# Moving the triangular solve's multiplier copies to the Scalar engine and the norm clamp to GpSimd, with a reordered Vector step

A Trainium2 kernel in raw Bass, reviewed for correctness before it was run.

## The reference

~~~python
import numpy as np
import jax
import jax.numpy as jnp
def _softmax(x, axis=-1):
    return jax.nn.softmax(x, axis=axis)
def _gelu(x):
    return jax.nn.gelu(x, approximate=True)
def _silu(x):
    return jax.nn.silu(x)
def _sigmoid(x):
    return jax.nn.sigmoid(x)
def _layernorm(x, axis=-1, eps=1e-05):
    m = jnp.mean(x, axis=axis, keepdims=True)
    v = jnp.var(x, axis=axis, keepdims=True)
    return (x - m) / jnp.sqrt(v + eps)
def _scatter_add(tgt, idx, src, axis=0):
    return tgt.at[idx].add(src)
def _segment_sum(src, seg, n):
    return jax.ops.segment_sum(src, seg, n)
kernel_name = 'mk_sandwich_d1_jaxref_r2_46a774'
def setup_inputs(seed: int=0):
    np.random.seed(seed)
    _w = jnp.asarray
    def _L0_attn_setup():
        import jax, jax.numpy as jnp
        import numpy as np
        from jax import lax
        B, T, D, H = (4, 2048, 512, 16)
        d = D // H
        key = jax.random.key(seed)
        k0, k1, k2, k3, k4 = jax.random.split(key, 5)
        s = 1.0 / np.sqrt(D)
        x = jax.random.normal(k0, (B, T, D), dtype=jnp.float32)
        Wv = jax.random.normal(k1, (D, D), dtype=jnp.float32) * s
        Wo = jax.random.normal(k2, (D, D), dtype=jnp.float32) * s
        Wg = jax.random.normal(k3, (H, D), dtype=jnp.float32) * s
        Wb = jax.random.normal(k4, (H, D), dtype=jnp.float32) * s
        return {'x': x, 'Wv': Wv, 'Wo': Wo, 'Wg': Wg, 'Wb': Wb}
    _L0_attn_in = _L0_attn_setup()
    def _L0_ffn_setup():
        import jax, jax.numpy as jnp
        import numpy as np
        LN_EPS = 0.001
        EPS = 1e-05
        QB = 128.0
        def ste_round(x):
            return x + jax.lax.stop_gradient(jnp.round(x) - x)
        key = jax.random.key(seed)
        k1, k2 = jax.random.split(key)
        x = jax.random.normal(k1, (4, 4096, 512), dtype=jnp.float32)
        weight = jax.random.normal(k2, (512, 512), dtype=jnp.float32) * 0.02
        ln_gamma = jnp.ones((512,), dtype=jnp.float32)
        ln_beta = jnp.zeros((512,), dtype=jnp.float32)
        return {'x': x, 'weight': weight, 'ln_gamma': ln_gamma, 'ln_beta': ln_beta}
    _L0_ffn_in = _L0_ffn_setup()
    _d = {'L0_attn_x': _L0_attn_in['x'], 'L0_attn_Wv': _L0_attn_in['Wv'], 'L0_attn_Wo': _L0_attn_in['Wo'], 'L0_attn_Wg': _L0_attn_in['Wg'], 'L0_attn_Wb': _L0_attn_in['Wb'], 'L0_ffn_weight': _L0_ffn_in['weight'], 'L0_ffn_ln_gamma': _L0_ffn_in['ln_gamma'], 'L0_ffn_ln_beta': _L0_ffn_in['ln_beta']}
    _x0 = _d['L0_attn_x']
    _d['L0_attn_x'] = jax.random.normal(jax.random.fold_in(jax.random.key(seed), 1), (4, 4096, 512), dtype=_x0.dtype)
    del _x0
    return _d
def reference(L0_attn_x, L0_attn_Wv, L0_attn_Wo, L0_attn_Wg, L0_attn_Wb, L0_ffn_weight, L0_ffn_ln_gamma, L0_ffn_ln_beta):
    def _L0_attn_ref(x, Wv, Wo, Wg, Wb):
        import jax, jax.numpy as jnp
        import numpy as np
        from jax import lax
        B, T, D, H = (4, 2048, 512, 16)
        d = D // H
        Bb, Tt, Dd = x.shape
        dd = Dd // H
        rk = x.reshape(Bb, Tt, H, dd)
        rk = rk / jnp.maximum(jnp.linalg.norm(rk, axis=-1, keepdims=True), 1e-12)
        wk = jnp.pad(rk[:, :-1], ((0, 0), (1, 0), (0, 0), (0, 0)))
        v = (x @ Wv.T).reshape(Bb, Tt, H, dd)
        gate = jax.nn.sigmoid(x @ Wg.T)
        beta = jax.nn.sigmoid(x @ Wb.T)
        def step(S, inp):
            rk_t, wk_t, v_t, g_t, b_t = inp
            pred = jnp.einsum('bhk,bhkd->bhd', wk_t, S)
            err = (v_t - pred) * b_t[..., None]
            S = S + wk_t[..., None] * err[..., None, :]
            o = jnp.einsum('bhk,bhkd->bhd', rk_t, S) * g_t[..., None]
            return (S, o)
        to_time = lambda a: jnp.moveaxis(a, 1, 0)
        xs = (to_time(rk), to_time(wk), to_time(v), to_time(gate), to_time(beta))
        S0 = jnp.zeros((Bb, H, dd, dd), x.dtype)
        _, out = lax.scan(step, S0, xs)
        out = jnp.moveaxis(out, 0, 1).reshape(Bb, Tt, Dd)
        return out @ Wo.T
    def _L0_ffn_ref(x, weight, ln_gamma, ln_beta):
        import jax, jax.numpy as jnp
        import numpy as np
        LN_EPS = 0.001
        EPS = 1e-05
        QB = 128.0
        def ste_round(x):
            return x + jax.lax.stop_gradient(jnp.round(x) - x)
        mu = jnp.mean(x, axis=-1, keepdims=True)
        var = jnp.var(x, axis=-1, keepdims=True)
        xn = (x - mu) * jax.lax.rsqrt(var + LN_EPS) * ln_gamma + ln_beta
        beta = jnp.mean(jnp.abs(weight))
        w_q = jnp.clip(ste_round(weight / (beta + EPS)), -1.0, 1.0)
        gamma = jnp.max(jnp.abs(xn))
        xq = jnp.clip(xn * QB / gamma, -QB + EPS, QB - EPS)
        y = jnp.einsum('bsd,du->bsu', xq, w_q)
        return y * (gamma * beta / QB)
    x = L0_attn_x
    x = x + _layernorm(_L0_attn_ref(_layernorm(x, axis=-1), L0_attn_Wv, L0_attn_Wo, L0_attn_Wg, L0_attn_Wb), axis=-1)
    x = x + _layernorm(_L0_ffn_ref(_layernorm(x, axis=-1), L0_ffn_weight, L0_ffn_ln_gamma, L0_ffn_ln_beta), axis=-1)
    return x
_drawn_inputs = setup_inputs
def setup_inputs(seed=0):
    import zlib
    import numpy as np
    out = dict(_drawn_inputs(seed))
    spreads = {'L0_ffn_ln_gamma': (1.0, 0.2), 'L0_ffn_ln_beta': (0.0, 0.1)}
    factors = {}
    for name, (base, spread) in spreads.items():
        noise = np.random.default_rng([zlib.crc32(name.encode()), seed]).standard_normal(out[name].shape)
        drawn = base * np.exp(spread * noise) if base else spread * noise
        out[name] = jnp.asarray(drawn.astype(out[name].dtype))
    for name, factor in factors.items():
        out[name] = (out[name] * factor).astype(out[name].dtype)
    return out
~~~

## The kernel before

This version passed the check below.

Parts that the change does not touch are left out, as marked.

~~~python
from contextlib import ExitStack
import concourse.bass as bass
from concourse import mybir
ALU = mybir.AluOpType
ACT = mybir.ActivationFunctionType
AX_X = mybir.AxisListType.X
F32 = mybir.dt.float32
F16 = mybir.dt.float16
I32 = mybir.dt.int32
RMAX = bass.bass_isa.ReduceOp.max
RADD = bass.bass_isa.ReduceOp.add
P = 128
B, T, D, H = 4, 4096, 512, 16
HD = D // H
C = P // B
KB = D // P
HB = P // HD
NT = T // C
BODY = 8
HALF = C // 2
LN_EPS = 1e-5
FFN_LN_EPS = 1e-3
QB, Q_EPS = 128.0, 1e-5
NORM2_MIN = 1e-24
LN_SHIFT = 40
G = 4
NG = NT // G
PARTS3 = ((0, 0), (0, 1), (1, 0))
def setup(nc, io, k):
    with ExitStack() as ctx:
        def sb(name, shape, dt=F32):
            return ctx.enter_context(nc.sbuf_tensor(name, shape, dt))
        def sem(name):
            return ctx.enter_context(nc.semaphore(name))
# ... lines 35 to 56 left out
        banks = [ctx.enter_context(nc.psum_tensor(f"sbank{i}", [P, D], F32)) for i in range(2)]
# ... lines 58 to 79 left out
        def _(pool):
# ... lines 81 to 106 left out
            pool.wait_ge(attn_s, 2)
            pool.tensor_scalar(k["attn_eps"][:, :], attn_sq[:, :], LN_EPS, None, ALU.mult).then_inc(attn_s, 1)
            pool.wait_ge(attn_s, 3)
        @block.tensor
# ... lines 111 to 130 left out
        def _(act):
# ... lines 132 to 140 left out
            act.wait_ge(turned, len(turns) + 2)
            nc.scalar.activation(k["gb_cols"][:, :], banks[1][:, 0:2 * KB], ACT.Copy).then_inc(rows_s, 1)
            act.wait_ge(rows_s, 1)
        @block.vector
        def _(dve):
# ... lines 146 to 151 left out
            dve.wait_ge(loaded["g"], 32)
            dve.tensor_reduce(top[0:2 * H, 2:3], raw_g[:, :], AX_X, ALU.max, apply_absolute_value=True).then_inc(top_s, 2)
            dve.wait_ge(loaded["f"], 16)
            dve.tensor_reduce(top[:, 3:4], raw["f"][:, :, :].rearrange("p k n -> p (k n)"), AX_X, ALU.add,
                              apply_absolute_value=True).then_inc(top_s, 1)
            dve.wait_ge(all_s, 2)
            dve.tensor_scalar(top_floor[:, :], top_all[:, :], 1e-30, None, ALU.max).then_inc(scale_s, 1)
            dve.wait_ge(scale_s, 1)
            dve.tensor_scalar(pow2[:, :].bitcast(I32), top_floor[:, :].bitcast(I32), 0x7F800000, None,
                              ALU.bitwise_and).then_inc(scale_s, 1)
            dve.wait_ge(scale_s, 2)
            dve.tensor_scalar(unit[:, :], pow2[:, :], 2.0, None, ALU.mult).then_inc(scale_s, 1)
            dve.wait_ge(scale_s, 3)
            dve.reciprocal(down[:, :], unit[:, :]).then_inc(scale_s, 1)
            dve.wait_ge(scale_s, 4)
            dve.tensor_scalar(k["gate_unit"][:, :], unit[:, 2:3], -1.0, None, ALU.mult)
            dve.tensor_scalar(k["w_mean"][:, :], top_all[:, 3:4], 1.0 / (D * D), None, ALU.mult).then_inc(thr_s, 1)
            dve.wait_ge(thr_s, 1)
            dve.tensor_scalar(thr[:, 0:1], k["w_mean"][:, :], Q_EPS, 0.5, ALU.add, ALU.mult).then_inc(thr_s, 1)
            dve.tensor_scalar(thr[:, 1:2], k["w_mean"][:, :], Q_EPS, -0.5, ALU.add, ALU.mult).then_inc(thr_s, 1)
            dve.wait_ge(thr_s, 3)
            dve.tensor_scalar(above[:, :, :], raw["f"][:, :, :], thr[:, 0:1], None, ALU.is_gt).then_inc(cmp_s, 1)
            dve.tensor_scalar(below[:, :, :], raw["f"][:, :, :], thr[:, 1:2], None, ALU.is_lt).then_inc(cmp_s, 1)
            dve.wait_ge(cmp_s, 2)
            dve.tensor_tensor(k["wq"][:, :, :], above[:, :, :], below[:, :, :], ALU.subtract).then_inc(wq_s, 1)
            dve.wait_ge(wq_s, 1)
            dve.tensor_reduce(wq_sum[:, :], k["wq"][:, :, :], AX_X, ALU.add).then_inc(wq_summed, 1)
            dve.wait_ge(wq_summed, 1)
            dve.tensor_scalar(wq_mean[:, :], wq_sum[:, :], -1.0 / D, None, ALU.mult).then_inc(wq_meaned, 1)
            dve.wait_ge(wq_meaned, 1)
            for kb in range(KB):
                dve.tensor_scalar(k["wq"][:, kb, :], k["wq"][:, kb, :], wq_mean[:, kb:kb + 1], None,
                                  ALU.add).then_inc(wq_centred, 1)
            dve.wait_ge(scaled, len(turns) + 1)
            dve.tensor_reduce(wo_sum[:, :], wt["o"][:, :, :], AX_X, ALU.add).then_inc(wo_summed, 1)
            dve.wait_ge(wo_summed, 1)
            dve.tensor_scalar(wo_mean[:, :], wo_sum[:, :], -1.0 / D, None, ALU.mult).then_inc(wo_meaned, 1)
            dve.wait_ge(wo_meaned, 1)
            for kb in range(KB):
                dve.tensor_scalar(wt["o"][:, kb, :], wt["o"][:, kb, :], wo_mean[:, kb:kb + 1], None,
                                  ALU.add).then_inc(wo_centred, 1)
            dve.wait_ge(wo_centred, KB)
            pairs = ((k["wv"], wt["v"]), (k["wo"], wt["o"]), (k["wgb"], wt_g))
# ... lines 195 to 204 left out
LAG_LOAD = 13
LAG_STATS = 12
LAG_VAR = 11
LAG_XHAT = 10
LAG_TURN = 9
LAG_NORM = 8
LAG_V = 7
LAG_GRAM = 6
LAG_KEYS = 1
LAG_PART = -1
LAG_OUT = -2
LAG_Y = -3
LAG_RES = -4
LAG_STATS2 = -5
LAG_Z = -6
LAG_MAX = -7
FIRST, LAST = -LAG_LOAD, NT - 1 - LAG_MAX
def attention(nc, io, k):
    with ExitStack() as ctx:
        def sb(name, shape, dt=F32):
            return ctx.enter_context(nc.sbuf_tensor(name, shape, dt))
        def bank(name):
            return ctx.enter_context(nc.psum_tensor(name, [P, D], F32))
        def sem(name):
            return ctx.enter_context(nc.semaphore(name))
# ... lines 230 to 282 left out
        MULT = 2 * P
# ... lines 284 to 302 left out
        def spread(a):
            return a.unsqueeze(2).to_broadcast([P, H, HD])
        def heads(a):
            return a.rearrange("p (h e) -> p h e", h=H)
        def on(base, step, lag):
            n = times(base, BODY, step + lag)
            return n, (step + lag) % BODY, not isinstance(n, int) or 0 <= n < NT
        def upto(count):
            return min(count, NT) if isinstance(count, int) else count
        def times(base, many, more):
            return more if base is None else base * many + more
        def wait(eng, semaphore, count):
            if not isinstance(count, int) or count > 0:
                eng.wait_ge(semaphore, count)
        def quads(base, step, lag):
            return times(base, BODY // 4, (step + lag) // 4)
        def halves(base, step, lag):
            return times(base, BODY // 2, (step + lag) // 2)
        def eights(base, step, lag):
            return times(base, BODY // 8, (step + lag) // 8)
        def run(step):
            for j in range(FIRST, LAST + 1):
                step(None, j)
        def later(l):
            def at(ring):
                return xt[:, ring % 4, :, :, :].rearrange("p a k (b t) -> p (a k b) t", b=B)
            return (at(l + 3)[:, :, C - 1:C], at(l)[:, :, 0:C - 1],
                    ps_xt.rearrange("p (m t) -> p m t", t=C))
        block = ctx.enter_context(nc.Block())
        def rows(t, base, step, lag):
            return t[:, bass.ds(times(base, BODY * C, (step + lag) * C), C), :]
        def tile(t, ring):
            return t[:, ring, :]
        @block.sync
        def _(sp):
            def step(base, j):
                n, l, live = on(base, j, LAG_LOAD)
                if live:
                    wait(sp, s["xhat_done"], n - 3)
                    wait(sp, s["xhi_done"], n - 3)
                    wait(sp, s["sq_done"], n - 3)
                    wait(sp, s["ln_sums"], n - 3)
                    for b in range(B):
                        sp.dma_start(x_in[C * b:C * b + C, l % 4, :], io["x"][b, C * n:C * n + C, :]).then_inc(x_loaded[l % 4], 16)
# ... lines 347 to 384 left out
            for i in range(4):
                sp.wait_ge(x1_stored[i], 16 * NT // 4)
        @block.gpsimd
        def _(pool):
            pool.memset(state[:, 0, :], 0.0).then_inc(s["state_done"], 1)
            pool.memset(key_bd[:, :, :, :], 0.0).then_inc(s["keybd_zero"], 1)
            pool.memset(kbd[:, :, :, :, :], 0.0).then_inc(s["kbd_zero"], 1)
            pool.memset(gates[:, BODY - 1, :], 0.0).then_inc(s["first_gate"], 1)
            def step(base, j):
                n, l, live = on(base, j, LAG_XHAT)
                if live:
                    wait(pool, s["ln_var"], n + 1)
                    wait(pool, s["sq_done"], n - 1)
                    sc = ln_sc[:, l % 2, :]
                    pool.tensor_tensor(sc[:, 2:3], ln_var[:, l % 2:l % 2 + 1], k["ln_eps"][:, :], ALU.add).then_inc(s["ln_veps"], 1)
                    wait(pool, s["ln_veps"], n + 1)
                    pool.tensor_tensor(sc[:, 0:1], sc[:, 2:3], k["neg_half"][:, :], ALU.pow).then_inc(s["ln_rstd"], 1)
# ... lines 402 to 434 left out
                if live:
                    wait(pool, s["y_var"], n + 1)
                    wait(pool, s["x1_done"], n - 1)
                    sc = y_sc[:, l % 2, :]
                    pool.tensor_tensor(sc[:, 2:3], y_var[:, l % 2:l % 2 + 1], k["attn_eps"][:, :], ALU.add).then_inc(s["y_veps"], 1)
                    wait(pool, s["y_veps"], n + 1)
                    pool.tensor_tensor(sc[:, 0:1], sc[:, 2:3], k["neg_half"][:, :], ALU.pow).then_inc(s["y_rstd"], 1)
# ... lines 442 to 444 left out
                    wait(pool, s["xhi_done"], n + 1)
                    wait(pool, s["xt_psum"], n - 1)
                    pool.tensor_tensor(x_part[:, l % 2, 1, :], x_hat[:, l % 4, :], x_part[:, l % 2, 0, :],
                                       ALU.subtract).then_inc(s["xlo_done"], 1)
                n, l, live = on(base, j, LAG_Z)
                if live:
                    wait(pool, s["z_var"], n + 1)
                    wait(pool, s["z_done"], n - 1)
                    kept = k["z_scale"][:, 2 * n:2 * n + 2]
                    pool.tensor_scalar(z_veps[:, l % 2:l % 2 + 1], z_var[:, l % 2:l % 2 + 1], 1.0 + FFN_LN_EPS, LN_EPS * FFN_LN_EPS,
                                       ALU.mult, ALU.add).then_inc(s["z_veps"], 1)
                    wait(pool, s["z_veps"], n + 1)
                    pool.tensor_tensor(kept[:, 0:1], z_veps[:, l % 2:l % 2 + 1], k["neg_half"][:, :], ALU.pow).then_inc(s["z_rstd"], 1)
                    wait(pool, s["z_rstd"], n + 1)
                    pool.tensor_tensor(kept[:, 1:2], z_mean[:, l % 4, 0:1], kept[:, 0:1], ALU.mult).then_inc(s["z_scale"], 1)
                n, l, live = on(base, j, LAG_NORM)
                if live:
                    y, t = rn0[:, l % 2, :], rn_t[:, :, :]
                    wait(pool, s["rn0_done"], n + 1)
                    pool.tensor_tensor(t[:, 0, :], y, y, ALU.mult).then_inc(s["rn_sq"], 1)
                    wait(pool, s["rn_sq"], n + 1)
                    pool.tensor_tensor(t[:, 1, :], t[:, 0, :], ss[:, l % 2, :], ALU.mult).then_inc(s["rn_half"], 1)
                    wait(pool, s["rn_half"], n + 1)
                    pool.tensor_scalar(t[:, 2, :], t[:, 1, :], -0.5, 1.5, ALU.mult, ALU.add).then_inc(s["rn_three"], 1)
                    wait(pool, s["rn_three"], n + 1)
                    wait(pool, s["key_done"], n - 1)
                    pool.tensor_tensor(rn[:, l % 2, :], t[:, 2, :], y, ALU.mult).then_inc(s["rn_done"], 1)
                n, l, live = on(base, j, LAG_GRAM)
                if live:
                    wait(pool, s["gram_done"], n + 1)
                    wait(pool, s["bmask_done"], n + 1)
                    wait(pool, s["sys_done"], times(base, BODY // 2, (j + LAG_GRAM) // 2))
                    pool.tensor_tensor(m_t[:, :, l % 2, :], gram[:, :, :], b_mask[:, :, :], ALU.mult).then_inc(s["mt_done"], 1)
                n, l, live = on(base, j, LAG_PART)
# ... lines 479 to 483 left out
                n, l, live = on(base, j, 0)
                if live:
                    wait(pool, s["err_done"], n + 1)
                    wait(pool, s["v_done"], n + 1)
                    wait(pool, s["o_done"], n)
                    pool.tensor_tensor(pred[:, :], val[:, l, :], err[:, l % 2, :], ALU.subtract).then_inc(s["pred_done"], 1)
                    wait(pool, s["pred_done"], n + 1)
                    wait(pool, s["ohi_done"], n)
                    wait(pool, s["olo_done"], n)
                    wait(pool, gate_done[l], eights(base, j, 0) * 16 + 16)
                    pool.tensor_tensor(heads(o_g[:, :]), heads(pred[:, :]), spread(gate[:, l, :]),
                                       ALU.mult).then_inc(s["o_done"], 1)
            run(step)
        @block.scalar
        def _(act):
            def step(base, j):
                n, l, live = on(base, j, LAG_STATS)
                if live:
                    act.wait_ge(x_loaded[l % 4], quads(base, j, LAG_STATS) * (16 * B) + 16 * B)
                    wait(act, s["ln_sums"], n)
                    wait(act, s["z_var"], upto(j - 1 + LAG_STATS2 + 1))
                    wait(act, s["ln_mean"], n - 1)
                    nc.scalar.activation(unread["ln", "sum"][:, :], x_in[:, l % 4, :], ACT.Copy,
                                         accum_out=ln_sum[:, l % 2:l % 2 + 1]).then_inc(s["ln_sums"], 1)
                n, l, live = on(base, j, 0)
                if live:
                    wait(act, s["turned_psum"], n + 1)
                    wait(act, s["err_psum"], n)
                    nc.scalar.activation(rhs[:, :], ps_chain[:, :], ACT.Copy).then_inc(s["turned_done"], 1)
                n, l, live = on(base, j, LAG_RES)
                if live:
                    wait(act, s["y_psum"], n + 1)
                    wait(act, s["y_var"], n)
                    wait(act, s["ln_var"], upto(j - 1 + LAG_VAR + 1))
                    wait(act, s["y_veps"], n - 1)
                    nc.scalar.activation(unread["ln", "var"][:, :], ps_y[:, :], ACT.Square, scale=D ** -0.5,
                                         accum_out=y_var[:, l % 2:l % 2 + 1]).then_inc(s["y_var"], 1)
                n, l, live = on(base, j, LAG_STATS2)
                if live:
                    wait(act, s["z_var"], n)
                    wait(act, s["ln_sums"], upto(j + LAG_STATS + 1))
                    wait(act, s["z_mean"], n + 1)
                    wait(act, s["z_veps"], n - 1)
                    nc.scalar.activation(unread["ln", "sum"][:, :], x1[:, l % 4, :], ACT.Square, scale=D ** -0.5, bias=z_mean[:, l % 4, 1:2],
                                         accum_out=z_var[:, l % 2:l % 2 + 1]).then_inc(s["z_var"], 1)
# ... lines 529 to 537 left out
                if live:
# ... lines 539 to 546 left out
                    nc.scalar.activation(x_part[:, l % 2, 0, :], x_in[:, l % 4, :], ACT.Identity,
                                         scale=sc[:, 0:1], bias=sc[:, 1:2]).then_inc(s["xhi_done"], 1)
                    wait(act, s["ss_sum"], n - 1)
                    nc.scalar.activation(x_sq[:, l % 2, :], x_in[:, l % 4, :], ACT.Square,
                                         scale=sc[:, 0:1], bias=sc[:, 1:2]).then_inc(s["sq_done"], 1)
                n, l, live = on(base, j, LAG_PART)
                if live:
                    wait(act, s["o_done"], n + 1)
                    wait(act, s["ot_psum"], n - 1)
                    nc.scalar.activation(o_part[:, l % 2, 0, :], o_g[:, :], ACT.Copy).then_inc(s["ohi_done"], 1)
                n, l, live = on(base, j, LAG_NORM)
                if live:
                    wait(act, s["ss_done"], n + 1)
                    wait(act, s["rn0_done"], n)
                    nc.scalar.activation(ss_ln[:, :], ss[:, l % 2, :], ACT.Ln, scale=float(2 ** LN_SHIFT)).then_inc(s["ln_done"], 1)
                    wait(act, s["ln_done"], n + 1)
                    wait(act, s["rn_done"], n - 1)
                    nc.scalar.activation(rn0[:, l % 2, :], ss_ln[:, :], ACT.Exp, scale=-0.5,
                                         bias=k["rn_bias"][:, 0:1]).then_inc(s["rn0_done"], 1)
                n, l, live = on(base, j, LAG_GRAM)
                if live:
                    wait(act, s["gram_psum"], n + 1)
                    wait(act, s["mt_done"], n)
                    nc.scalar.activation(gram[:, :, :].rearrange("p i h -> p (i h)"), ps_gram[:, :], ACT.Copy).then_inc(s["gram_done"], 1)
                n, l, live = on(base, j, LAG_V)
                if live:
                    wait(act, s["v_psum"], n + 1)
                    wait(act, s["o_done"], n - 7)
                    wait(act, s["rhs_done"], n - 7)
                    nc.scalar.activation(val[:, l, :], ps_v[:, :], ACT.Copy).then_inc(s["v_done"], 1)
                n, l, live = on(base, j, 0)
                if live:
                    wait(act, s["err_psum"], n + 1)
                    wait(act, s["s_psum"], n - 1)
                    wait(act, s["pred_done"], n - 1)
                    nc.scalar.activation(err[:, l % 2, :], ps_chain[:, :], ACT.Copy).then_inc(s["err_done"], 1)
                n, l, live = on(base, j, LAG_TURN)
                if live:
# ... lines 585 to 587 left out
                    nc.scalar.activation(last, src[:, :, 0:1], ACT.Copy)
                    nc.scalar.activation(most, src[:, :, 1:C], ACT.Copy).then_inc(s["xt_done"], 1)
                n, l, live = on(base, j, LAG_V)
                if live:
                    wait(act, s["kt_psum"], n + 1)
                    wait(act, s["gram_psum"], n - 1)
                    nc.scalar.activation(kt[:, l % 2, :, :].rearrange("p k t -> p (k t)"), ps_v[:, :],
                                         ACT.Copy).then_inc(s["kt_done"], 1)
                n, l, live = on(base, j, 0)
                if live:
                    wait(act, s["s_psum"], n + 1)
                    wait(act, s["pred_psum"], n)
                    nc.scalar.activation(state[:, (l + 1) % 2, :], ps_s[:, :], ACT.Copy).then_inc(s["state_done"], 1)
                n, l, live = on(base, j, LAG_OUT)
                if live:
                    wait(act, s["ot_psum"], n + 1)
                    wait(act, s["y_psum"], n - 1)
                    nc.scalar.activation(ot[:, l % 2, :, :, :].rearrange("p a k t -> p (a k t)"), ps_ot[:, :].bitcast(F16),
                                         ACT.Copy).then_inc(s["ot_done"], 1)
                n, l, live = on(base, j, LAG_V)
                if live:
# ... lines 609 to 613 left out
                    wait(act, s["gates_done"], n)
                    nc.scalar.activation(g_den[:, :], g_exp[:, l % 2, :], ACT.Identity, bias=k["one"][:, 0:1]).then_inc(s["gden_done"], 1)
                n, l, live = on(base, j, LAG_Z)
                if live:
                    wait(act, s["z_scale"], n + 1)
                    wait(act, s["max_done"], n + 1)
                    wait(act, s["min_done"], n + 1)
                    wait(act, s["x1_done"], n + 1)
                    sc = k["z_scale"][:, 2 * n:2 * n + 2]
                    nc.scalar.activation(ps_zn[:, :], x1[:, l % 4, :], ACT.Identity,
                                         scale=sc[:, 0:1], bias=sc[:, 1:2]).then_inc(s["z_done"], 1)
            nc.scalar.preload_act_table_set("natural_log_exp_and_others")
            run(step)
        @block.vector
        def _(dve):
            def pair(base, j, ahead):
                q = j // 2 + ahead
                return times(base, BODY // 2, q), base is not None or 0 <= q < NT // 2, q % 2, times(base, BODY // 4, q // 2)
            def systems(base, j):
                q, live, r, _ = pair(base, j, 2)
                if live and j % 2 == 0:
                    wait(dve, s["mt_done"], q * 2 + 2)
                    wait(dve, s["tt_done"], q - 1)
                    dve.transpose(sys[:, r, :, :], m_t[:, :, :, :].rearrange("p i a h -> p i (a h)")).then_inc(s["sys_done"], 1)
            def diagonal(base, j):
                q, live, r, _ = pair(base, j, 2)
                if live and j % 2 == 0:
                    dve.wait_ge(s["sys_done"], q + 1)
                    flat = sys[:, r, :, :].rearrange("p i k -> p (i k)")
                    dve.memset(flat[:, 0:C * C:C + 1], 1.0).then_inc(s["diag_done"], 1)
            def columns(j):
                return (1, 8) if j % 2 == 0 else (8, HALF)
            def factors(r, c, lo, hi):
                return ps_elim[r][:, MULT:MULT + (C - 1 - lo) * (hi - lo)].rearrange("p (i k) -> p i k", k=hi - lo)
            def multipliers(base, j):
                lo, hi = columns(j)
                for (q, live, r, before), lo, hi in ((pair(base, j, 1), lo + HALF - 1, hi + HALF - 1), (pair(base, j, 2), lo, hi)):
                    if not live:
                        continue
                    if lo == 1:
                        dve.wait_ge(s["diag_done"], q + 1)
                    else:
                        dve.wait_ge(elim_prod[r], before * (C - 2) + (lo - 1))
                    dve.tensor_copy(factors(r, lo, lo, hi), sys[:, r, lo + 1:C, lo:hi]).then_inc(elim_mult[r], 1)
            def third(j, part):
                lo, hi = columns(j)
                return range(lo + (hi - lo) * part // 3, lo + (hi - lo) * (part + 1) // 3)
            def solve(base, j, mine):
                lo, hi = columns(j)
                for c in mine:
                    old = (pair(base, j, 1), c + HALF - 1, lo + HALF - 1, hi + HALF - 1)
                    young = (pair(base, j, 2), c, lo, hi)
                    for (q, live, r, before), c, first, end in (old, young):
                        if not live:
                            continue
                        shape = [P, C - 1 - c, c]
                        tmp = ps_elim[r][:, 0:(C - 1 - c) * c].rearrange("p (i k) -> p i k", k=c)
                        if c == first:
                            quarter = (1, 8, HALF, 8 + HALF - 1).index(first)
                            dve.wait_ge(elim_mult[r], before * 4 + (quarter + 1))
                        if c > 1:
                            dve.wait_ge(elim_done[r], before * (C - 2) + (c - 1))
                        dve.tensor_tensor(tmp, factors(r, c, first, end)[:, c - first:C - 1 - first, c - first:c - first + 1].to_broadcast(shape),
                                          sys[:, r, c:c + 1, 0:c].to_broadcast(shape), ALU.mult).then_inc(elim_prod[r], 1)
                    for (q, live, r, before), c, first, end in (old, young):
                        if not live:
                            continue
                        dst = sys[:, r, c + 1:C, 0:c]
                        tmp = ps_elim[r][:, 0:(C - 1 - c) * c].rearrange("p (i k) -> p i k", k=c)
                        dve.wait_ge(elim_prod[r], before * (C - 2) + c)
                        dve.tensor_tensor(dst, dst, tmp, ALU.add).then_inc(elim_done[r], 1)
            def solved(base, j):
                q, live, r, before = pair(base, j, 1)
                if live and j % 2 == 1:
                    dve.wait_ge(elim_done[r], before * (C - 2) + (C - 2))
                    wait(dve, s["err_psum"], q * 2 - 2)
                    dve.transpose(t_t[:, r, :, :, :].rearrange("p i a h -> p i (a h)"), sys[:, r, :, :]).then_inc(s["tt_done"], 1)
            dve.memset(k["z_ends"][:, 0, :], -3.0e38).then_inc(s["max_done"], 1)
            dve.memset(k["z_ends"][:, 1, :], 3.0e38).then_inc(s["min_done"], 1)
            def step(base, j):
                def right_side():
                    n, l, live = on(base, j, 0)
                    if live:
                        wait(dve, s["pred_psum"], n + 1)
                        wait(dve, s["v_done"], n + 1)
                        wait(dve, s["err_psum"], n)
                        dve.tensor_tensor(rhs[:, :], val[:, l, :], ps_chain[:, :], ALU.subtract).then_inc(s["rhs_done"], 1)
                systems(base, j)
                diagonal(base, j)
                if j % 2 == 0:
                    right_side()
                multipliers(base, j)
                if j % 2 == 0:
                    solve(base, j, third(j, 0))
                else:
                    solve(base, j, third(j, 0)[:1])
                    right_side()
                    solve(base, j, third(j, 0)[1:])
                m, k_l, k_live = on(base, j, LAG_TURN)
                if k_live:
                    wait(dve, s["sq_done"], m + 1)
                    wait(dve, s["ss_done"], m)
                    dve.tensor_reduce(ss_raw[:, :], heads(x_sq[:, k_l % 2, :]), AX_X, ALU.add).then_inc(s["ss_sum"], 1)
                if k_live:
                    wait(dve, s["ss_sum"], m + 1)
                    wait(dve, s["ln_done"], m - 1)
                    wait(dve, s["rn_half"], m - 1)
                    dve.tensor_scalar(ss[:, k_l % 2, :], ss_raw[:, :], NORM2_MIN, None, ALU.max).then_inc(s["ss_done"], 1)
                n, l, live = on(base, j, LAG_RES)
                if live:
                    wait(dve, s["z_done"], n - 3)
                    if not isinstance(n, int) or n >= 4:
                        dve.wait_ge(x1_stored[l % 4], quads(base, j, LAG_RES) * 16)
                    dve.wait_ge(res_loaded[l % 2], halves(base, j, LAG_RES) * (16 * B) + 16 * B)
                    wait(dve, s["y_rstd"], n + 1)
                    wait(dve, s["z_mean"], n - 1)
                    dve.scalar_tensor_tensor(out=x1[:, l % 4, :], in0=ps_y[:, :], scalar=y_sc[:, l % 2, 0:1], in1=x_res[:, l % 2, :],
                                             op0=ALU.mult, op1=ALU.add, accum_out=z_sum[:, l % 2:l % 2 + 1]).then_inc(s["x1_done"], 1)
                solve(base, j, third(j, 1))
                n, l, live = on(base, j, LAG_MAX)
                if live:
                    wait(dve, s["z_done"], n + 1)
                    dve.wait_ge(s["max_done"], n + 1)
                    dve.tensor_tensor(k["z_ends"][:, 0, :], ps_zn[:, :], k["z_ends"][:, 0, :], ALU.max).then_inc(s["max_done"], 1)
                    dve.wait_ge(s["min_done"], n + 1)
                    dve.tensor_tensor(k["z_ends"][:, 1, :], ps_zn[:, :], k["z_ends"][:, 1, :], ALU.min).then_inc(s["min_done"], 1)
                n, l, live = on(base, j, LAG_V)
                if live:
                    wait(dve, s["key_done"], n + 1)
                    wait(dve, s["pred_psum"], n - 7)
                    wait(dve, s["gram_psum"], n - 7)
                    dve.transpose(key_t[:, l, :, :], heads(key[:, l % 2, :])).then_inc(s["keyt_done"], 1)
                solve(base, j, third(j, 2))
                n, l, live = on(base, j, LAG_V)
                if live:
                    wait(dve, s["gden_done"], n + 1)
                    wait(dve, gate_done[(l + 1) % 8], eights(base, j, LAG_V + 1) * 16)
                    wait(dve, s["keyb_done"], n - 7)
                    wait(dve, s["o_done"], n - 7)
                    dve.reciprocal(gates[:, l, :], g_den[:, :]).then_inc(s["gates_done"], 1)
                solved(base, j)
            run(step)
        @block.tensor
        def _(pe):
# ... lines 758 to 770 left out
            def gram_ready(base, j):
                n, l, live = on(base, j, LAG_GRAM)
                if live:
                    wait(pe, s["ot_done"], upto(j - 1 + LAG_OUT + 1))
                    wait(pe, s["xt_done"], upto(times(base, BODY, j + LAG_TURN)))
                    wait(pe, kbd_loaded[l % 2], halves(base, j, LAG_GRAM) * (16 * HB) + 16 * HB)
            def update_ready(base, j):
# ... lines 778 to 786 left out
            WHOLE = 3 * KB
            SHARE = WHOLE // 4
            def step(base, j):
# ... lines 790 to 843 left out
                if live:
                    wait(pe, s["gram_done"], upto(times(base, BODY, j + LAG_GRAM + 1)))
                    wait(pe, s["ot_done"], upto(j - 1 + LAG_OUT + 1))
                    if not on(base, j, LAG_GRAM)[2]:
# ... lines 848 to 883 left out
                if live:
                    wait(pe, s["ot_done"], n)
                    wait(pe, s["xt_done"], upto(j + LAG_TURN + 1))
                    if not on(base, j, LAG_TURN)[2]:
                        wait(pe, s["gram_done"], upto(j + LAG_GRAM + 1))
# ... lines 889 to 904 left out
FLAG_LOAD = 5
FLAG_Z = 3
FLAG_T = 2
FLAG_CLIP = 1
FBODY = 8
def feed_forward(nc, io, k):
    with ExitStack() as ctx:
        def sb(name, shape, dt=F32):
            return ctx.enter_context(nc.sbuf_tensor(name, shape, dt))
        def sem(name):
            return ctx.enter_context(nc.semaphore(name))
# ... lines 916 to 938 left out
        ps_z = [ctx.enter_context(nc.psum_tensor(f"ps_z{i}", [P, G * P], F32)) for i in range(KB)]
        ps_f = [ctx.enter_context(nc.psum_tensor(f"ps_f{i}", [P, D], F32)) for i in range(G)]
# ... lines 941 to 973 left out
        def _(pool):
            pool.wait_ge(s["f_unit"], 3)
            def rstd(j, lag, i):
                g, r, live = on(j, lag)
                if live:
                    n, m = g * G + i, (g * G + i) % (2 * G)
                    pool.wait_ge(s["f_var"], n + 1)
                    wait(pool, s["f_rstd"], n - 2 * G + 1)
                    pool.tensor_tensor(y_veps[:, m:m + 1], y_var[:, m:m + 1], y_eps[:, 0:1], ALU.add).then_inc(s["f_veps"], 1)
                    pool.wait_ge(s["f_veps"], n + 1)
                    wait(pool, s["f_res"], n - 2 * G + 1)
# ... lines 985 to 991 left out
        def _(act):
            act.wait_ge(s["f_gb"], 1)
            def inputs(j, lag, blocks):
                g, r, live = on(j, lag)
                for kb in blocks if live else ():
# ... lines 997 to 999 left out
                    nc.scalar.activation(u[:, kb, :], ps_z[kb][:, :], ACT.Identity, scale=gb[:, kb:kb + 1],
                                         bias=gb[:, KB + kb:KB + kb + 1]).then_inc(s["f_u"], 1)
            def squares(j, lag, i):
                g, r, live = on(j, lag)
                if live:
# ... lines 1005 to 1010 left out
            def step(j):
# ... lines 1012 to 1015 left out
                if live:
                    act.wait_ge(s["f_clip"], g + 1)
                    wait(act, s["f_y"], (g - 1) * G)
                    nc.scalar.activation(xq[:, r % 2, 0, :, :], uc[:, :, :], ACT.Copy).then_inc(s["f_hi"], 1)
                inputs(j, FLAG_T, (0,))
                squares(j, 0, 1)
# ... lines 1022 to 1026 left out
        def _(dve):
# ... lines 1028 to 1032 left out
            dve.tensor_tensor(ends[:, :, :], ends_g[:, :, :], k["beta_bc"][:, :].unsqueeze(1).to_broadcast(both),
                              ALU.add).then_inc(s["f_ends"], 1)
            dve.wait_ge(s["f_ends"], 2)
            dve.tensor_reduce(top[:, :], ends[:, :, :].rearrange("p m n -> p (m n)"), AX_X, ALU.max,
                              apply_absolute_value=True).then_inc(s["f_rowtop"], 1)
            dve.wait_ge(s["f_turned"], 1)
            dve.tensor_reduce(topmost[:, :], ps_f[0][0:1, 0:P], AX_X, ALU.max).then_inc(s["f_rowtop"], 1)
            dve.wait_ge(s["f_turned"], 2)
            dve.tensor_copy(top_all[:, :], ps_f[1][:, 0:1]).then_inc(s["f_top"], 1)
            dve.wait_ge(s["f_top"], 1)
            dve.reciprocal(inv[:, :], top_all[:, :]).then_inc(s["f_top"], 1)
            dve.wait_ge(s["f_top"], 2)
            dve.tensor_scalar(q_scale[:, :], inv[:, :], QB, None, ALU.mult).then_inc(s["f_scaled"], 1)
            dve.tensor_tensor(unit_t[:, :], top_all[:, :], k["w_mean"][:, :], ALU.mult).then_inc(s["f_scaled"], 1)
            dve.wait_ge(s["f_scaled"], 2)
            dve.tensor_scalar(gb[:, :], k["gb_cols"][:, :], q_scale[:, 0:1], None, ALU.mult).then_inc(s["f_gb"], 1)
            dve.tensor_scalar(unit[:, :], unit_t[:, :], 1.0 / QB, None, ALU.mult).then_inc(s["f_unit"], 1)
            dve.wait_ge(s["f_unit"], 1)
            dve.reciprocal(down[:, :], unit[:, :]).then_inc(s["f_unit"], 1)
# ... lines 1052 to 1054 left out
            def output(j, lag, i):
                g, r, live = on(j, lag)
                if live:
# ... lines 1058 to 1061 left out
                    dve.scalar_tensor_tensor(out=res[:, r % 2, i, :], in0=ps_f[i][:, :], scalar=y_rstd[:, m:m + 1], in1=x1[:, r, i, :],
                                             op0=ALU.mult, op1=ALU.add).then_inc(s["f_res"], 1)
            def norm(j, tiles):
                g, r, live = on(j, FLAG_Z)
# ... lines 1066 to 1120 left out
def build(nc, x, Wv, Wo, Wg, Wb, Wf, gamma, beta, out):
    io = dict(x=x, Wv=Wv, Wo=Wo, Wg=Wg, Wb=Wb, Wf=Wf, gamma=gamma, beta=beta, out=out)
    with ExitStack() as ctx:
        def sb(name, shape, dt=F32):
            return ctx.enter_context(nc.sbuf_tensor(name, shape, dt))
        k = dict(
# ... lines 1127 to 1135 left out
            x1_dram=nc.dram_tensor("x1_scratch", (NT, P, D), F32).ap(),
# ... lines 1137 to 1140 left out
_INS = ["L0_attn_x", "L0_attn_Wv", "L0_attn_Wo", "L0_attn_Wg", "L0_attn_Wb", "L0_ffn_weight", "L0_ffn_ln_gamma", "L0_ffn_ln_beta"]
def kernel(**inputs):
# ... lines 1143 to 1148 left out
    for name in _INS:
        a = _np.ascontiguousarray(inputs[name])
        arrays[f"in_{name}"] = a
        args.append(nc.dram_tensor(f"in_{name}", a.shape, _mybir.dt.from_np(a.dtype), kind="ExternalInput").ap())
    out = nc.dram_tensor("out_0", (B, T, D), F32, kind="ExternalOutput").ap()
# ... lines 1154 to 1157 left out
~~~

## The change

The change takes load off the Vector engine in the attention loop. The copies that stage elimination multipliers from `sys` into `ps_elim` become Scalar engine activations, and the clamp from `ss_raw` to `ss` becomes a GpSimd `tensor_scalar`. The Vector step then runs its reduction, the running max/min and the right side ahead of the first third of the solve. This gives the Scalar engine time to deliver the factors.

~~~diff
--- before.py
+++ after.py
@@ -327,8 +327,15 @@
             def at(ring):
                 return xt[:, ring % 4, :, :, :].rearrange("p a k (b t) -> p (a k b) t", b=B)
             return (at(l + 3)[:, :, C - 1:C], at(l)[:, :, 0:C - 1],
                     ps_xt.rearrange("p (m t) -> p m t", t=C))
+        def pair(base, j, ahead):
+            q = j // 2 + ahead
+            return times(base, BODY // 2, q), base is not None or 0 <= q < NT // 2, q % 2, times(base, BODY // 4, q // 2)
+        def columns(j):
+            return (1, 8) if j % 2 == 0 else (8, HALF)
+        def factors(r, c, lo, hi):
+            return ps_elim[r][:, MULT:MULT + (C - 1 - lo) * (hi - lo)].rearrange("p (i k) -> p i k", k=hi - lo)
         block = ctx.enter_context(nc.Block())
         def rows(t, base, step, lag):
             return t[:, bass.ds(times(base, BODY * C, (step + lag) * C), C), :]
         def tile(t, ring):
@@ -456,8 +463,14 @@
                     wait(pool, s["z_veps"], n + 1)
                     pool.tensor_tensor(kept[:, 0:1], z_veps[:, l % 2:l % 2 + 1], k["neg_half"][:, :], ALU.pow).then_inc(s["z_rstd"], 1)
                     wait(pool, s["z_rstd"], n + 1)
                     pool.tensor_tensor(kept[:, 1:2], z_mean[:, l % 4, 0:1], kept[:, 0:1], ALU.mult).then_inc(s["z_scale"], 1)
+                n, l, live = on(base, j, LAG_TURN)
+                if live:
+                    wait(pool, s["ss_sum"], n + 1)
+                    wait(pool, s["ln_done"], n - 1)
+                    wait(pool, s["rn_half"], n - 1)
+                    pool.tensor_scalar(ss[:, l % 2, :], ss_raw[:, :], NORM2_MIN, None, ALU.max).then_inc(s["ss_done"], 1)
                 n, l, live = on(base, j, LAG_NORM)
                 if live:
                     y, t = rn0[:, l % 2, :], rn_t[:, :, :]
                     wait(pool, s["rn0_done"], n + 1)
@@ -495,9 +508,21 @@
                                        ALU.mult).then_inc(s["o_done"], 1)
             run(step)
         @block.scalar
         def _(act):
+            def multipliers(base, j, ahead):
+                lo, hi = columns(j)
+                if ahead == 1:
+                    lo, hi = lo + HALF - 1, hi + HALF - 1
+                q, live, r, before = pair(base, j, ahead)
+                if live:
+                    if lo == 1:
+                        act.wait_ge(s["diag_done"], q + 1)
+                    else:
+                        act.wait_ge(elim_prod[r], before * (C - 2) + (lo - 1))
+                    nc.scalar.activation(factors(r, lo, lo, hi), sys[:, r, lo + 1:C, lo:hi], ACT.Copy).then_inc(elim_mult[r], 1)
             def step(base, j):
+                multipliers(base, j, 1)
                 n, l, live = on(base, j, LAG_STATS)
                 if live:
                     act.wait_ge(x_loaded[l % 4], quads(base, j, LAG_STATS) * (16 * B) + 16 * B)
                     wait(act, s["ln_sums"], n)
@@ -509,8 +534,9 @@
                 if live:
                     wait(act, s["turned_psum"], n + 1)
                     wait(act, s["err_psum"], n)
                     nc.scalar.activation(rhs[:, :], ps_chain[:, :], ACT.Copy).then_inc(s["turned_done"], 1)
+                multipliers(base, j, 2)
                 n, l, live = on(base, j, LAG_RES)
                 if live:
                     wait(act, s["y_psum"], n + 1)
                     wait(act, s["y_var"], n)
@@ -625,11 +651,8 @@
             nc.scalar.preload_act_table_set("natural_log_exp_and_others")
             run(step)
         @block.vector
         def _(dve):
-            def pair(base, j, ahead):
-                q = j // 2 + ahead
-                return times(base, BODY // 2, q), base is not None or 0 <= q < NT // 2, q % 2, times(base, BODY // 4, q // 2)
             def systems(base, j):
                 q, live, r, _ = pair(base, j, 2)
                 if live and j % 2 == 0:
                     wait(dve, s["mt_done"], q * 2 + 2)
@@ -640,22 +663,8 @@
                 if live and j % 2 == 0:
                     dve.wait_ge(s["sys_done"], q + 1)
                     flat = sys[:, r, :, :].rearrange("p i k -> p (i k)")
                     dve.memset(flat[:, 0:C * C:C + 1], 1.0).then_inc(s["diag_done"], 1)
-            def columns(j):
-                return (1, 8) if j % 2 == 0 else (8, HALF)
-            def factors(r, c, lo, hi):
-                return ps_elim[r][:, MULT:MULT + (C - 1 - lo) * (hi - lo)].rearrange("p (i k) -> p i k", k=hi - lo)
-            def multipliers(base, j):
-                lo, hi = columns(j)
-                for (q, live, r, before), lo, hi in ((pair(base, j, 1), lo + HALF - 1, hi + HALF - 1), (pair(base, j, 2), lo, hi)):
-                    if not live:
-                        continue
-                    if lo == 1:
-                        dve.wait_ge(s["diag_done"], q + 1)
-                    else:
-                        dve.wait_ge(elim_prod[r], before * (C - 2) + (lo - 1))
-                    dve.tensor_copy(factors(r, lo, lo, hi), sys[:, r, lo + 1:C, lo:hi]).then_inc(elim_mult[r], 1)
             def third(j, part):
                 lo, hi = columns(j)
                 return range(lo + (hi - lo) * part // 3, lo + (hi - lo) * (part + 1) // 3)
             def solve(base, j, mine):
@@ -697,29 +706,31 @@
                         wait(dve, s["pred_psum"], n + 1)
                         wait(dve, s["v_done"], n + 1)
                         wait(dve, s["err_psum"], n)
                         dve.tensor_tensor(rhs[:, :], val[:, l, :], ps_chain[:, :], ALU.subtract).then_inc(s["rhs_done"], 1)
+                def squares():
+                    m, k_l, k_live = on(base, j, LAG_TURN)
+                    if k_live:
+                        wait(dve, s["sq_done"], m + 1)
+                        wait(dve, s["ss_done"], m)
+                        dve.tensor_reduce(ss_raw[:, :], heads(x_sq[:, k_l % 2, :]), AX_X, ALU.add).then_inc(s["ss_sum"], 1)
+                def extremes():
+                    n, l, live = on(base, j, LAG_MAX)
+                    if live:
+                        wait(dve, s["z_done"], n + 1)
+                        dve.wait_ge(s["max_done"], n + 1)
+                        dve.tensor_tensor(k["z_ends"][:, 0, :], ps_zn[:, :], k["z_ends"][:, 0, :], ALU.max).then_inc(s["max_done"], 1)
+                        dve.wait_ge(s["min_done"], n + 1)
+                        dve.tensor_tensor(k["z_ends"][:, 1, :], ps_zn[:, :], k["z_ends"][:, 1, :], ALU.min).then_inc(s["min_done"], 1)
                 systems(base, j)
                 diagonal(base, j)
                 if j % 2 == 0:
                     right_side()
-                multipliers(base, j)
-                if j % 2 == 0:
-                    solve(base, j, third(j, 0))
-                else:
-                    solve(base, j, third(j, 0)[:1])
+                squares()
+                extremes()
+                if j % 2 == 1:
                     right_side()
-                    solve(base, j, third(j, 0)[1:])
-                m, k_l, k_live = on(base, j, LAG_TURN)
-                if k_live:
-                    wait(dve, s["sq_done"], m + 1)
-                    wait(dve, s["ss_done"], m)
-                    dve.tensor_reduce(ss_raw[:, :], heads(x_sq[:, k_l % 2, :]), AX_X, ALU.add).then_inc(s["ss_sum"], 1)
-                if k_live:
-                    wait(dve, s["ss_sum"], m + 1)
-                    wait(dve, s["ln_done"], m - 1)
-                    wait(dve, s["rn_half"], m - 1)
-                    dve.tensor_scalar(ss[:, k_l % 2, :], ss_raw[:, :], NORM2_MIN, None, ALU.max).then_inc(s["ss_done"], 1)
+                solve(base, j, third(j, 0))
                 n, l, live = on(base, j, LAG_RES)
                 if live:
                     wait(dve, s["z_done"], n - 3)
                     if not isinstance(n, int) or n >= 4:
@@ -729,15 +740,8 @@
                     wait(dve, s["z_mean"], n - 1)
                     dve.scalar_tensor_tensor(out=x1[:, l % 4, :], in0=ps_y[:, :], scalar=y_sc[:, l % 2, 0:1], in1=x_res[:, l % 2, :],
                                              op0=ALU.mult, op1=ALU.add, accum_out=z_sum[:, l % 2:l % 2 + 1]).then_inc(s["x1_done"], 1)
                 solve(base, j, third(j, 1))
-                n, l, live = on(base, j, LAG_MAX)
-                if live:
-                    wait(dve, s["z_done"], n + 1)
-                    dve.wait_ge(s["max_done"], n + 1)
-                    dve.tensor_tensor(k["z_ends"][:, 0, :], ps_zn[:, :], k["z_ends"][:, 0, :], ALU.max).then_inc(s["max_done"], 1)
-                    dve.wait_ge(s["min_done"], n + 1)
-                    dve.tensor_tensor(k["z_ends"][:, 1, :], ps_zn[:, :], k["z_ends"][:, 1, :], ALU.min).then_inc(s["min_done"], 1)
                 n, l, live = on(base, j, LAG_V)
                 if live:
                     wait(dve, s["key_done"], n + 1)
                     wait(dve, s["pred_psum"], n - 7)
~~~

## The check

The check is the build for the chip, then a run in the instruction-level simulator with its race detector on. The run must end, and the outputs must be finite and agree with the reference within bounds. The ways it can end:

A. it passes
B. a data race: two accesses to the same memory (SBUF, PSUM or DRAM) that nothing orders, a PSUM bank conflict among them
C. a semaphore race: a wait that different increments can meet, or an increment or clear that is not ordered with a wait and can change what the wait sees
D. deadlock or hang: instructions wait on each other for ever, whether the build finds the cycle, the simulator stops, or the run times out
E. NaN or inf turns up in an output or on the way
F. wrong values: finite, but they differ from the reference by more than the check allows
G. a read of memory that was never written or still holds another tile's data, or an access out of bounds
H. the build refuses the kernel: no space, an operand or instruction that the hardware rules do not allow, or a check of the builder such as low-precision accumulation
I. the chip stops the program with an error

## The review, before the run

**Highest risk: `ps_elim[r]`, now shared by two engines.** Before the change, only the Vector engine used these buffers in the code shown. Products `tmp` sit at columns 0 up to at most 240. Factors start at `MULT` = 256 and end at most at 256 + 30·7 = 466. The bytes are disjoint. The `bank` helper makes `[P, D]` F32, which is 2 KiB per partition, so if `ps_elim` comes from it, both areas lie in one bank on all four quadrants.

The Scalar copy is released by `act.wait_ge(elim_prod[r], before * (C - 2) + (lo - 1))`. That proves product `lo-1` was written and the old factors were read. It does not prove that the add reading `tmp`, which increments `elim_done[r]`, has finished.

- **Even j, older pair, lo = 16.** The wait is `before*30 + 15`. In step j-1, `solve` issues product 30 of the older pair and product 15 of the younger. It then issues add 30 on the other buffer and add 15 on this one. Product 15 releases the Scalar engine at the head of its step j. It writes 15·7 = 105 factors per partition while add 15 still has to read 240 `tmp` values from the same bank.
- **Odd j, older pair, lo = 23.** The gap is the same: product 22 releases the copy while add 22 may still be reading.
- **Odd j, younger pair, lo = 8.** In steady state it may be that `turned_psum` n+1 needs this step's `rhs_done`, which the Vector engine issues after add 7; the two would then be ordered. At j = -3 and -1 the lag-0 work is not live and only `elim_prod` ≥ 7 holds.
- **lo = 1.** `diag_done` follows `sys_done`, `tt_done` and the earlier pair's last `elim_done`. This is ordered.

No later Scalar wait closes the first two cases. The tail of Scalar step j-1 needs `s_psum`, `keyt_done` and `z_scale`, and none of these follows the last add of Vector step j-1. The Trainium skill's "PSUM — Partial Sum Buffer" page says Scalar and Vector accesses to the same bank and quadrant collide even at different addresses, and asks for guarding by bank. The old wait sufficed when one in-order engine did both. With two engines it should be `elim_done`.

**`sys` values.** Add c writes columns 0..c-1. The Scalar engine reads columns lo and up, before any add with c > lo. Add `lo-1` touches columns 0..lo-2 only, so the elements are disjoint and the copied values correct. Later overwrites wait behind `elim_mult[r]`.

**`elim_mult` counts.** There are four copies per pair, starting at 1, 8, 16 and 23. The consumer waits for `before * 4 + (quarter + 1)`. Only the Scalar engine increments it. The first third always contains `first`. Safe.

**`ss_raw` / `ss`.** GpSimd waits for `ss_sum` n+1. The Vector engine waits for `ss_done` m before rewriting `ss_raw`. Both readers of the `ss` ring are covered by `ln_done` and `rn_half` at n-1. `ss_done` has one incrementing engine. Safe.

**Deadlock.** On odd j, `right_side()` now precedes `solve`, and `turned_psum` can arrive before the Scalar engine reaches `multipliers(base, j, 2)`. The older copy needs only Vector step j-1. `squares` needs `sq_done` from Scalar step j-1 and `ss_done` from GpSimd step j-1. `extremes` needs the end of Scalar step j-1. GpSimd's `ss_sum` wait needs an early instruction of Vector step j. No cycle found in the code shown.

**`ps_zn`, `z_ends`, `rhs`.** These moved earlier with their waits intact. `z_done` still waits for `max_done` and `min_done`, and `rhs` still waits for `err_psum` n.

**Shapes, scope and numerics.** Both sides of the copy are [P, C-1-lo, hi-lo]. The helpers now sit above the block, so all engines see them. The copy and clamp keep the arithmetic, and the clamp uses the same NORM2_MIN. No uninitialised read is introduced.

**Least trustworthy place:** the `elim_prod` wait in the Scalar engine's `multipliers`. The main doubt is whether the detector judges PSUM by bank or by byte.

Chances: A 25%, B 66%, C 2%, D 3%, E 0.5%, F 1.5%, G 0.5%, H 1%, I 0.5%.

Forecast: B

## The result

The version failed with a data race.

~~~text
PsumBankConflict: PSUM bank conflict (core 0): Activation WRITE(ps_elim0) and the earlier DVE READ(ps_elim0) both use PSUM bank 0, partitions 0-31, and nothing orders them: the earlier instruction is DVE instruction #66 and engine Activation is only synchronized with DVE instructions through #65. Two engines may not access one 2048-byte PSUM bank within the same 32-partition quadrant at the same time, reads included and whether or not their bytes overlap (here partitions 0-127 on DVE and 0-127 on Activation): the bank is one single-ported RAM per partition and the hardware does not arbitrate. On trn2 the NEFF runs to completion and NRT reports TRAINIUM_NC_ERROR_TYPE_PSUM_COLLISION (NRT_EXEC_COMPLETED_WITH_ERR, code 1004), a colliding read can return corrupted data and a colliding Activation or DVE write is mostly dropped; measured for every pairing of a PE write, an Activation read or write and a DVE read or write in one block, clean across quadrants and across banks. Order the two with a semaphore wait, or put them on different banks. (neuron-cc's scheduler fences such pairs, in a pass concourse does not run; Tile serializes the accesses to each PSUM bank.)
Prior Instruction I-22962 : DVE TensorTensor wait:S[elim_prod0]>=7 out=[dt.float32@sys_set+256:[[2048, 128], [32, 24], [1, 7]]] in=[dt.float32@sys_set+256:[[2048, 128], [32, 24], [1, 7]], dt.float32@ps_elim0_set:[[512, 128], [1, 168]]] op=AluOpType.add  update:S[elim_done0]++1
Current Instruction I-12966 : ACT Activation wait:S[elim_prod0]>=7 out=[dt.float32@ps_elim0_set+256:[[512, 128], [1, 184]]] in=[dt.float32@sys_set+296:[[2048, 128], [32, 23], [1, 8]], 0, 1, 0] func=ActivationFunctionType.Copy  update:S[elim_mult0]++1
~~~

## The repair

A later version passed the same check. Against the failing version:

~~~diff
--- before.py
+++ after.py
@@ -512,19 +512,19 @@
             def multipliers(base, j, ahead):
                 lo, hi = columns(j)
                 if ahead == 1:
                     lo, hi = lo + HALF - 1, hi + HALF - 1
                 q, live, r, before = pair(base, j, ahead)
                 if live:
                     if lo == 1:
                         act.wait_ge(s["diag_done"], q + 1)
                     else:
-                        act.wait_ge(elim_prod[r], before * (C - 2) + (lo - 1))
+                        act.wait_ge(elim_done[r], before * (C - 2) + (lo - 1))
                     nc.scalar.activation(factors(r, lo, lo, hi), sys[:, r, lo + 1:C, lo:hi], ACT.Copy).then_inc(elim_mult[r], 1)
             def step(base, j):
                 multipliers(base, j, 1)
                 n, l, live = on(base, j, LAG_STATS)
                 if live:
                     act.wait_ge(x_loaded[l % 4], quads(base, j, LAG_STATS) * (16 * B) + 16 * B)
                     wait(act, s["ln_sums"], n)
                     wait(act, s["z_var"], upto(j - 1 + LAG_STATS2 + 1))
                     wait(act, s["ln_mean"], n - 1)
~~~

## Why

The failing line is the release of the Scalar copy: `act.wait_ge(elim_prod[r], before * (C - 2) + (lo - 1))`. It shows that product `lo - 1` has been written into `ps_elim[r]`. It does not show that the add which reads this product back has finished.

The two printed instructions can be placed.
- The Scalar copy reads `sys_set+296`. That is row 9, column 8 (9·32 + 8), with 23 rows of 8 columns. So lo = 8, hi = 16, and 23·8 = 184 values go to `MULT` = 256 onward.
- The wait value is 7 on ring 0, so `before` = 0 and q = 0. With lo = 8 this is the younger pair (`ahead` 2) at odd j, which gives j = -3.
- The Vector add writes `sys_set+256`, row 8, with 24 rows of 7 columns. That is c = 7, and it reads 24·7 = 168 values of `tmp` from column 0. It belongs to the same pair in step j = -4.

The order of events follows. In step -4 the older pair has q = -1 and is not live. `solve` therefore issues product 7 and, directly after it, the add of column 7. Product 7 raises `elim_prod[0]` to 7, and that one increment makes both the add and the Scalar copy ready. The copy writes columns 256 to 439 while the add may still be reading columns 0 to 167. The bytes are disjoint, but the message puts both in PSUM bank 0 on partitions 0-127. The statement that Scalar is synchronized through #65 while the add is #66 fits a wait that covers the product and stops one instruction short.

Before the change, the Vector engine made this copy itself with a `tensor_copy` under the same wait. One engine used the bank for these accesses, so the two-engine rule did not arise. Moving the copy to another engine kept a wait that covers the data but not the bank.

The repair is one line: the wait becomes `elim_done[r]` at the same count. `elim_done[r]` is raised by the add, 30 times per pair (C - 2), so `before * 30 + (lo - 1)` is reached when add `lo - 1` is complete. In the other direction, the next Vector access to that buffer is product `lo`. It already waits for `elim_mult[r]` because `c == first`. The Scalar copy thus has the bank to itself between the two waits.

This cures the race, since it orders the two accesses. The same expression serves lo = 8, 16 and 23. For all three, add `lo - 1` is in Vector step j-1, so the longer wait does not depend on later Vector work.

The GpSimd clamp on `ss`, the new order of `squares`, `extremes` and `right_side`, and the hoisted helpers have nothing to do with the fault. The repair leaves them as they are, and the repaired version passed. The `lo == 1` branch with `diag_done` was sound and is also unchanged.

The message names only the first conflict. Whether the copies at lo = 16 and lo = 23 would have been reported in turn is not run, although by the code they have the same gap. No time is shown for either version.

## On a chip

It could do harm on a chip: the Trainium skill's "PSUM — Partial Sum Buffer" page says that Scalar and Vector accesses to one bank and quadrant collide even on disjoint columns, with status 1004 and mostly wrong data for the colliding reader. Here the reader is the add, so wrong `tmp` values would enter `sys`. Whether the two overlap in time in this kernel was not run on a chip.

## The review in hindsight

The review was right in letter and cause. The deciding step was asking which instruction the wait really covers: "It does not prove that the add reading `tmp`, which increments `elim_done[r]`, has finished." It joined that to the bank rule rather than stopping at disjoint columns, and it named the `elim_done` wait that the repair uses.

It also found the reported trip. It thought that lo = 8 might be ordered in steady state but added: "At j = -3 and -1 the lag-0 work is not live and only `elim_prod` ≥ 7 holds." The message shows exactly that wait on ring 0, which by the code is j = -3. The case it listed first, lo = 16 at even j, comes later in the run.

Two of its steps rest on lines that are not printed. One is "`turned_psum` n+1 needs this step's `rhs_done`", which is wrong: `predict` raises `turned_psum` before `right_side` raises `rhs_done`. The other is that the Scalar tail needs `keyt_done`, for which no wait is printed. Neither carried the forecast.

The 25% left for passing came mainly from doubt over whether the detector judges PSUM by bank or by byte. The message settles that: between two engines it judges by bank and quadrant, "whether or not their bytes overlap".

## What to carry to other kernels

When work on a PSUM buffer moves from one engine to another, re-derive every wait around it, because a wait that was enough inside one engine's program may cover the data but not the bank. Name the last access of any kind that each other engine makes to that bank and quadrant before the moved work, and check that the wait covers that instruction, even if the bytes are disjoint. Check the reverse direction as well, and check the first trips, where waits that give order in steady state may not be live.
